# A change to a kernel

A Trainium2 kernel in raw Bass. Each change is traced through the code before it is run; then its result is given, and at the end why.

## The inputs

From the reference program:

~~~python
kernel_name = 'mk_xattn_seq_d2_seqx_r8_a4de69'
~~~

The reference program's inputs, by name, type and shape:

~~~text
x: float32 [4, 256, 256]
ctx_1024: float32 [4, 512, 128]
mask_BxS2_bk0: bool [4, 512]
L0_xattn_W_mem: float32 [256, 128]
L0_xattn_W_gate: float32 [256, 512]
L0_xattn_b_gate: float32 [256]
L0_xattn_norm_w: float32 [256]
L1_xattn_ln_q_g: float32 [256]
L1_xattn_ln_q_b: float32 [256]
L1_xattn_Wq: float32 [256, 1024]
L1_xattn_Wkv: float32 [128, 2048]
L1_xattn_Wo: float32 [1024, 256]
L1_xattn_attn_gate: float32 [1]
L1_xattn_ln_ff_g: float32 [256]
L1_xattn_ln_ff_b: float32 [256]
L1_xattn_W1: float32 [256, 1024]
L1_xattn_W2: float32 [1024, 256]
L1_xattn_ff_gate: float32 [1]
~~~

## The kernel

This version passes the check below. Parts that the changes do not touch are left out, as marked.

~~~python
from contextlib import ExitStack
import concourse.bass as bass
from concourse import mybir
F32 = mybir.dt.float32
F32R = mybir.dt.float32r
BF16 = mybir.dt.bfloat16
U8 = mybir.dt.uint8
I32 = mybir.dt.int32
ALU = mybir.AluOpType
ACT = mybir.ActivationFunctionType
AX_X = mybir.AxisListType.X
P = 128
BANK = 512
HI, LO = 0, 1
MASKED = -(2.0 ** 100)
RMS_EPS = 1e-6
LN_EPS = 1e-5
WARM_UP = 8
PROLOGUE = (
    ("wmem",), ("xT", 0), ("ctxT", 0), ("y", 0), ("scores", "ctx", 0, 0), ("exp", "ctx", 0, 0), ("ctxT", 2),
    ("ctxT", 1), ("norm", "ctx", 0, 0), ("weights",), ("spread", "ctx", 0, 0), ("mask",), ("ctxT", 3), ("u", 0),
    ("k", "hot", 0), ("splitq", 0), ("k", "hot", 3), ("gate", 0), ("k", "hot", 1), ("fuse", 0), ("rms", 0),
# ... lines 23 to 27 left out
STEADY = (
# ... lines 29 to 33 left out
LAST_BUT_ONE = (
# ... lines 35 to 39 left out
LAST = (
# ... lines 41 to 45 left out
LATE_VALUES = {(0, 0): (2,), (2, 3): (3,)}
TAIL = (
# ... lines 48 to 53 left out
def gated_attention_block(nc, x, ctx_in, mask, w_mem, w_gate, b_gate, norm_w, lnq_g, lnq_b, wq, wkv, wo,
                          attn_gate, lnf_g, lnf_b, w1, w2, ff_gate, out):
    B, N, D = x.shape
    M, E = ctx_in.shape[1:]
    INNER = wq.shape[1]
    FF = w1.shape[1]
    DH = 64
    H = INNER // DH
    T = N // P
    KT = M // P
    K = D // P
    PAIRS = H // 2
    FM = FF // P
    HOT = KT - 1
# ... lines 68 to 70 left out
        def between(b, slot):
            table = STEADY if b + 2 < B else LAST_BUT_ONE if b + 1 < B else LAST
            for stages in table[slot]:
                placed = []
                for st in stages:
                    if st[1] == "ctx":
                        placed.append((st[0], "ctx", b + st[2], 0))
                    elif st[0] in ("x2hat", "h2T", "split1", "split2"):
                        placed.append(st)
                    else:
                        placed.append((st[0], b + st[1]) + st[2:])
                yield placed
# ... lines 83 to 108 left out
                if projected:
                    yield ("wo", *projected)
                yield from first
                yield ("norm", "head", b, u)
                yield from before
                if held:
                    yield ("av", *held)
                    if (held[1] + 1) % nt == 0:
                        owed = (held[0], held[1] // nt)
                yield from after
                if projected and projected[1] == 3:
                    yield ("ln2", projected[0])
                held = (b, u)
        for st in TAIL:
            if st[0] == "spread":
                yield ("spread", "head", *held)
            elif st[0] == "av":
                yield ("av", *held)
            elif st[0] == "wo":
                if st[1] == 3 or owed:
                    yield ("wo", B - 1, st[1])
            else:
                yield st
    with ExitStack() as stack:
        def sb(name, shape, dt=F32):
            return stack.enter_context(nc.sbuf_tensor(name, shape, dt))
        def sem(name):
            return stack.enter_context(nc.semaphore(name))
        def psum(name, shape):
            return stack.enter_context(nc.psum_tensor(name, shape, F32))
        ident = sb("ident", [P, P])
        ones_rows = sb("ones_rows", [2, P])
        ones_bf = sb("ones_bf", [1, P], BF16)
        mask_u8 = sb("mask_u8", [1, B * M], U8)
        mask_bias = sb("mask_bias", [1, B * M], BF16)
        mask_tiles = sb("mask_tiles", [B * KT, P], U8)
        tile_any = sb("tile_any", [B * KT, 1])
        flag_work = sb("flag_work", [1, 4 * B])
        short_flag = sb("short_flag", [1, 1], I32)
        x_sb = sb("x_sb", [P, B * T, D])
        ctx_start = nc.sbuf_base
        ctx_sb = sb("ctx_sb", [P, B * KT, E])
        ctxT = sb("ctxT", [P, B, M])
        wmem_sb = sb("wmem_sb", [P, K, E])
        wmem_pair = sb("wmem_pair", [P, 2, K, E], F32R)
        gate_start = nc.sbuf_base
        gate_xT_pair = sb("gate_xT_pair", [P, 2, K, D], F32R)
        gate_mem_pair = sb("gate_mem_pair", [P, 2, 2 * D], F32R)
        ones_r = sb("ones_r", [2, P], F32R)
        bgate_hi = sb("bgate_hi", [2, D], F32R)
        bgate_parts = sb("bgate_parts", [2, D], F32R)
        normw_sb = sb("normw_sb", [P, D])
        ln_rows = sb("ln_rows", [P, 4, D])
        gates = sb("gates", [P, 4])
        half_pow = sb("half_pow", [P, T])
        stage = sb("stage", [P, 2048])
        wkv_sb = sb("wkv_sb", [P, 2 * INNER])
        wq_pair = sb("wq_pair", [P, 2, 2048], F32R)
        wo_pair = sb("wo_pair", [P, 2, 2048], F32R)
        th = sb("th", [P, T, D])
        fused = sb("fused", [P, T, D])
        xhat = sb("xhat", [P, T, D])
        xhT_pair = sb("xhT_pair", [P, 2, K, N], F32R)
        stats = sb("stats", [P, T, 6])
        mean_var = sb("mean_var", [P, T, 2])
        mean_var2 = sb("mean_var2", [P, B * T, 2])
        sumsq = sb("sumsq", [P, T])
        ms = sb("ms", [P, T])
        rms_r = sb("rms_r", [P, T])
        ve = sb("ve", [P, T])
        rstd = sb("rstd", [P, T])
        ve2 = sb("ve2", [P, B, T])
        rstd2 = sb("rstd2", [P, B, T])
        q_sb = sb("q_sb", [P, PAIRS, N])
        RING = 4
        neg_max = sb("neg_max", [P, RING, 4])
        row_sum = sb("row_sum", [P, RING, 4])
        row_rcp = sb("row_rcp", [P, RING, 4])
        expd = sb("expd", [P, RING, BANK])
        probs = sb("probs", [P, RING, BANK])
        probsT = sb("probsT", [P, 2, 4, N])
        oT_pair = sb("oT_pair", [P, 2, 2, 2, N], F32R)
        wgate_sb = probs[:, 2:4, :]
        gate_cT = th
        bgate_rows, bgate_lo = xhat[0:2, 0, :], xhat[0:2, 1, :]
        yT = sb("yT", [P, N])
        warm = yT[:, :].bitcast(BF16)
        uT_pair = sb("uT_pair", [P, 2, N], F32R)
        l0_start = nc.sbuf_base
        xT_pair = sb("xT_pair", [P, 2, K, N], F32R)
        ctx_probsT = sb("ctx_probsT", [P, KT, N])
        k_start = nc.sbuf_base
        k_split = sb("k_split", [P, PAIRS, KT, 2, P])
        v_sb = sb("v_sb", [P, KT, INNER])
        gelu_pair = nc.alloc_sbuf_tensor_at("gelu_pair", [P, FM, 2, 2 * N], F32R, offset=k_start)
        h2T_pair = nc.alloc_sbuf_tensor_at("h2T_pair", [P, 2, K, 2 * N], F32R, offset=l0_start)
        w1_parts = [nc.alloc_sbuf_tensor_at(n, [P, 2048], F32R, offset=at)
                    for n, at in (("w1_hi", ctx_start), ("w1_lo", gate_start))]
        bank = [psum(f"bank{i}", [P, BANK]) for i in range(8)]
        GEN, PROJ, SC, SPREAD, CONTEXT = bank[0:2], bank[2], bank[3:5], bank[5:7], bank[7]
        wq_p = wq_pair[:, :, :].rearrange("p h (k n) -> p h k n", k=K)
        w1_p = [part[:, :].rearrange("p (k n) -> p k n", k=K) for part in w1_parts]
        w2_p = wq_pair[:, :, :].rearrange("p h (i n) -> p h i n", n=D)
        wo_p = wo_pair[:, :, :].rearrange("p h (i n) -> p h i n", n=D)
        x_in = [sem(f"x_in{b}") for b in range(B)]
        ctx_arrived = [sem("ctx_first_in"), sem("ctx_rest_in")]
        w_in = {n: sem(f"{n}_in") for n in ("mask", "wmem", "wgate", "bgate", "normw", "ln", "gates", "wkv",
                                            "wq", "wo", "w1", "w2")}
        const_ready = sem("const_ready")
        flag_ready = sem("flag_ready")
        warm_ready = sem("warm_ready")
        flag_step = sem("flag_step")
        pool_step = sem("pool_step")
        gates_ready = sem("gates_ready")
        out_done = sem("out_done")
        pe = {k: sem(f"pe_{k}") for k in ("xT", "ctxT", "gatew", "gatem", "mask", "y", "scores", "spread",
                                          "u", "gate", "xhT", "k", "v", "q", "av", "wo", "h2T", "ff1", "ff2")}
        act = {k: sem(f"act_{k}") for k in ("xT", "y", "exp", "spread", "u", "tanh", "square", "xhT", "k", "v", "o",
                                            "h2T", "gelu", "geluhi", "wsplit", "gatew", "wmem", "bgate", "mask")}
        dve = {k: sem(f"dve_{k}") for k in ("xT", "u", "ctxT", "gatew", "wmem", "bgate", "negmax", "rcp", "spread",
                                            "gated", "ms", "ve", "xhat", "xhT", "k", "v", "q", "o", "wo",
                                            "ve2", "x2hat", "h2T", "gelu", "out", "wsplit", "mask")}
        pool = {k: sem(f"pool_{k}") for k in ("rms", "rstd", "probs", "rstd2", "wsplit", "scaled", "affine")}
        PRO = list(PROLOGUE)
        plans = {nt: PRO + list(body(nt)) for nt in (1, KT)}
        def counts(nt):
            seen, place = {}, {}
            for st in plans[nt]:
                seen[st[0]] = seen.get(st[0], 0) + 1
                place[st] = seen[st[0]]
            return place
        class Path:
            def __init__(self, nt):
                self.nt = nt
                self.plan = plans[nt]
                self.at = counts(nt)
                self.units = 4 * nt
                self.heads = 4 // nt
                self.uses = []
                self.use, last_use, turn = {}, {}, 0
                for at, st in enumerate(self.plan):
# ... lines 250 to 261 left out
            def bank(self, st, i=0):
                return self.uses[self.use[(st, i)]][0]
            def bank_free(self, st, i=0):
                before = self.uses[self.use[(st, i)]][1]
                return self.was_read(*before) if before else []
            def was_read(self, old, j):
                c = self.at[old]
                return {
                    "xT": [(dve["xT"], c)], "ctxT": [(dve["ctxT"], c)], "weights": [(dve["gatew"], j + 1)],
                    "tiles": [(flag_ready, 1)],
                    "y": [(act["y"], c)], "u": [(dve["u"], c)], "gate": [(dve["gated"], T * (c - 1) + j + 1)],
                    "xhT": [(dve["xhT"], c)], "k": [(dve["k"], c), (act["k"], c)],
                    "v": [(act["v"], (c + 1) // 2)] if c % 2 else [(dve["v"], c // 2)],
                    "q": [(dve["q"], c)], "h2T": [(dve["h2T"], c)],
                    "ff1": [(act["gelu"], c)], "ff2": [(dve["out"], c)],
                }[old[0]]
            def score_no(self, kind, b, u, t):
                return T * (self.at[("scores", kind, b, u)] - 1) + t
            @staticmethod
            def split_no(st):
                return 2 * ("splitq", "splito", "split1", "split2").index(st[0]) + st[1] + 1
            def last_unit(self, pair):
                return (2 * pair + 1) // self.heads
            def quads(self, b, u):
                return 4 * b + (u + 1) // self.nt
            def keys_of(self, b):
                return "hot" if self.nt == 1 else b
        paths = {nt: Path(nt) for nt in (1, KT)}
        def cols_of(st):
            return slice(st[1] * 1024, (st[1] + 1) * 1024)
        def split_matmul(bank_ap, lhs, rhs, start, stop):
            for n, (a, c) in enumerate(((HI, HI), (HI, LO), (LO, HI))):
                last = nc.tensor.matmul(bank_ap, lhs(a), rhs(c), start=start and n == 0, stop=stop and n == 2)
            return last
        def spread_to(eng, path, st, t):
            kind, b, u = st[1:]
            if kind == "ctx":
                if b:
                    eng.wait_ge(pe["u"], b)
                return ctx_probsT[:, :, t * P:(t + 1) * P]
            unit = b * path.units + u
            if unit >= 2:
                eng.wait_ge(pe["av"], unit - 1)
            return probsT[:, unit % 2, :, t * P:(t + 1) * P]
        def x2hat_buf(b):
            return xhat if b % 2 else fused
        def mem_view(part):
            return gate_mem_pair[:, part, D:2 * D].rearrange("e (p k) -> e k p", k=K)
        def mem_bank(bank_ap):
            return bank_ap[:, 0:D].rearrange("e (k p) -> e k p", k=K)
        block = stack.enter_context(nc.Block())
        @block.sync
        def _(sp):
            def load(dst, src, s):
                sp.dma_start(dst, src).then_inc(s, 16)
            def load_x(b):
                load(x_sb[:, b * T:(b + 1) * T, :], x[b].rearrange("(t p) d -> p t d", p=P), x_in[b])
            load_x(0)
            load(wmem_sb[:, :, :], w_mem.rearrange("(p k) e -> p k e", k=K), w_in["wmem"])
            load(wgate_sb, w_gate.rearrange("(k p) f -> p k f", p=P), w_in["wgate"])
            load(bgate_rows, b_gate.rearrange("(a d) -> a d", a=1).to_broadcast([2, D]), w_in["bgate"])
            load(ctx_sb[:, KT:B * KT, :], ctx_in[1:B].rearrange("b (t p) e -> p (b t) e", p=P), ctx_arrived[1])
            load(wkv_sb[:, :], wkv, w_in["wkv"])
            load(mask_tiles[:, :], mask.rearrange("b (t n) -> (b t) n", n=P), w_in["mask"])
            load(mask_u8[:, :], mask.rearrange("(a b) m -> a (b m)", a=1), w_in["mask"])
            load(stage[:, :].rearrange("p (k n) -> p k n", k=K), wq.rearrange("(p k) n -> p k n", k=K), w_in["wq"])
            load_x(1)
            load(normw_sb[:, :], norm_w.rearrange("(a d) -> a d", a=1).to_broadcast([P, D]), w_in["normw"])
            with nc.allow_non_contiguous_dma(reason="single values"):
                for i, v in enumerate((attn_gate, ff_gate)):
                    load(gates[:, i:i + 1], v.rearrange("(a c) -> a c", a=1).to_broadcast([P, 1]), w_in["gates"])
            for i, v in enumerate((lnq_g, lnq_b, lnf_g, lnf_b)):
                load(ln_rows[:, i, :], v.rearrange("(a d) -> a d", a=1).to_broadcast([P, D]), w_in["ln"])
            for b in range(2, B):
                load_x(b)
            sp.wait_ge(act["wsplit"], 2)
            sp.wait_ge(dve["wsplit"], 2)
            load(stage[:, :].rearrange("p (i n) -> p i n", n=D), wo.rearrange("(i p) n -> p i n", p=P), w_in["wo"])
            sp.wait_ge(act["wsplit"], 4)
            sp.wait_ge(pool["wsplit"], 2)
            load(stage[:, :].rearrange("p (k n) -> p k n", k=K), w1.rearrange("(p k) n -> p k n", k=K), w_in["w1"])
            sp.wait_ge(act["wsplit"], 6)
            sp.wait_ge(dve["wsplit"], 4)
            load(stage[:, :].rearrange("p (i n) -> p i n", n=D), w2.rearrange("(i p) n -> p i n", p=P), w_in["w2"])
            for b in range(B):
                for t in range(T):
                    sp.wait_ge(dve["out"], b * T + t + 1)
                    sp.dma_start(out[b, t * P:(t + 1) * P, :], x_sb[:, b * T + t, :]).then_inc(out_done, 16)
            sp.wait_ge(out_done, 16 * B * T)
        @block.gpsimd
        def _(gp):
            nc.gpsimd.memset(ident[:, :], 0.0).then_inc(pool_step, 1)
            nc.gpsimd.memset(ones_rows[:, :], 1.0).then_inc(const_ready, 1)
            nc.gpsimd.memset(ones_bf[:, :], 1.0).then_inc(const_ready, 1)
            gp.wait_ge(pool_step, 1)
            nc.gpsimd.affine_select(out=ident[:, :], in_=ident[:, :], compare_op=ALU.not_equal, fill=1.0, base=0,
                                    pattern=[[-1, P]], channel_multiplier=1).then_inc(const_ready, 1)
            nc.gpsimd.memset(half_pow[:, :], -0.5).then_inc(const_ready, 1)
            nc.gpsimd.memset(k_split[0:DH, :, :, 1, :], 0.0).then_inc(const_ready, 1)
            gp.wait_ge(const_ready, 5)
            nc.gpsimd.memset(k_split[DH:P, :, :, 0, :], 0.0).then_inc(const_ready, 1)
            def run(path, plan):
                for st in plan:
                    c = path.at[st]
                    if st[0] == "norm":
                        for t in range(T):
                            n = path.score_no(*st[1:], t)
                            r, hb = n % RING, (path.heads if st[1] == "head" else 1)
                            gp.wait_ge(dve["rcp"], n + 1)
                            if n >= RING:
                                gp.wait_ge(pe["spread"], n - RING + 1)
                            nc.gpsimd.tensor_tensor(
                                probs[:, r, :].rearrange("p (h k) -> p h k", h=hb),
                                expd[:, r, :].rearrange("p (h k) -> p h k", h=hb),
                                row_rcp[:, r, 0:hb].rearrange("p (h k) -> p h k", k=1).to_broadcast(
                                    [P, hb, BANK // hb]),
                                ALU.mult).then_inc(pool["probs"], 1)
                    elif st[0] == "rms":
                        gp.wait_ge(dve["ms"], c)
                        if c > 1:
                            gp.wait_ge(dve["ve"], c - 1)
                        nc.gpsimd.tensor_tensor(rms_r[:, :], ms[:, :], half_pow[:, :], ALU.pow
                                                ).then_inc(pool["rms"], 1)
                    elif st[0] == "ln1":
                        gp.wait_ge(dve["ve"], c)
                        if c > 1:
                            gp.wait_ge(dve["xhat"], c - 1)
                        nc.gpsimd.tensor_tensor(rstd[:, :], ve[:, :], half_pow[:, :], ALU.pow
                                                ).then_inc(pool["rstd"], 1)
                    elif st[0] == "ln2":
                        gp.wait_ge(dve["ve2"], c)
                        nc.gpsimd.tensor_tensor(rstd2[:, st[1], :], ve2[:, st[1], :], half_pow[:, :], ALU.pow
                                                ).then_inc(pool["rstd2"], 1)
                    elif st[0] in ("xhat", "x2hat"):
                        ln = 0 if st[0] == "xhat" else 2
                        n = path.at[st] if ln == 0 else B + path.at[st]
                        gp.wait_ge(dve[st[0]], c)
                        if n == 1:
                            gp.wait_ge(w_in["ln"], 64)
                        normed = x2hat_buf(st[1]) if ln else xhat
                        row = ln_rows[:, ln:ln + 2, :].rearrange("p (i a) d -> p i a d", a=1)
                        nc.gpsimd.tensor_tensor(normed[:, :, :], normed[:, :, :], row[:, 0].to_broadcast([P, T, D]),
                                                ALU.mult).then_inc(pool["scaled"], 1)
                        gp.wait_ge(pool["scaled"], n)
                        nc.gpsimd.tensor_tensor(normed[:, :, :], normed[:, :, :], row[:, 1].to_broadcast([P, T, D]),
                                                ALU.add).then_inc(pool["affine"], 1)
                    elif st[0] == "splito":
                        gp.wait_ge(act["wsplit"], path.split_no(st))
                        nc.gpsimd.tensor_tensor(wo_pair[:, LO, cols_of(st)], stage[:, cols_of(st)],
                                                wo_pair[:, HI, cols_of(st)].bitcast(F32), ALU.subtract
                                                ).then_inc(pool["wsplit"], 1)
            gp.wait_ge(const_ready, 6)
            run(paths[1], PRO)
            gp.wait_ge(flag_ready, 1)
            short = gp.value_load(short_flag[0:1, 0:1], min_val=0, max_val=1)
            with gp.If(short == 1):
                run(paths[1], paths[1].plan[len(PRO):])
            with gp.Else():
                run(paths[KT], paths[KT].plan[len(PRO):])
        @block.scalar
        def _(sc):
            sc.dma_start(ctx_sb[:, 0:KT, :], ctx_in[0].rearrange("(t p) e -> p t e", p=P)).then_inc(ctx_arrived[0], 16)
            def run(path, plan):
                for st in plan:
                    kind, c = st[0], path.at[st]
                    if kind == "xT":
                        b = st[1]
                        sc.wait_ge(pe["xT"], c)
                        if b:
                            sc.wait_ge(pe["gate"], T * b)
                        nc.scalar.copy(xT_pair[:, HI, :, :], path.bank(st)[:, :].rearrange("p (k n) -> p k n", k=K)
                                       ).then_inc(act["xT"], 1)
                    elif kind == "mask":
                        sc.wait_ge(w_in["mask"], 32)
                        nc.scalar.activation(mask_bias[:, :], mask_u8[:, :], ACT.Copy, scale=-MASKED, bias=MASKED
                                             ).then_inc(act["mask"], 1)
                    elif kind == "wmem":
                        sc.wait_ge(w_in["wmem"], 16)
                        nc.scalar.copy(wmem_pair[:, HI, :, :], wmem_sb[:, :, :]).then_inc(act["wmem"], 1)
                    elif kind == "weights":
                        sc.wait_ge(pe["gatew"], 1)
                        nc.scalar.copy(gate_xT_pair[:, HI, :, :],
                                       path.bank(st, 0)[:, :].rearrange("p (k n) -> p k n", k=K)
                                       ).then_inc(act["gatew"], 1)
                        sc.wait_ge(pe["gatew"], 3)
                        nc.scalar.copy(mem_view(HI), mem_bank(path.bank(st, 2))).then_inc(act["gatew"], 1)
                        sc.wait_ge(pe["gatem"], 1)
                        nc.scalar.copy(gate_mem_pair[:, HI, 0:D], path.bank(st, 3)[:, 0:D]).then_inc(act["gatew"], 1)
                        sc.wait_ge(w_in["bgate"], 16)
                        nc.scalar.copy(bgate_hi[:, :], bgate_rows).then_inc(act["bgate"], 1)
                    elif kind == "ln1" and c == 1:
                        sc.wait_ge(w_in["gates"], 32)
                        nc.scalar.activation(gates[:, 2:4], gates[:, 0:2], ACT.Tanh).then_inc(gates_ready, 1)
                    elif kind == "y":
                        sc.wait_ge(pe["y"], c)
                        if c > 1:
                            sc.wait_ge(pe["scores"], path.score_no("ctx", st[1] - 1, 0, T - 1) + 1)
                        nc.scalar.activation(yT[:, :], path.bank(st)[:, 0:N], ACT.Copy, scale=D ** -0.5
                                             ).then_inc(act["y"], 1)
                    elif kind == "exp":
                        for t in range(T):
                            n = path.score_no(*st[1:], t)
                            r, hb = n % RING, (path.heads if st[1] == "head" else 1)
                            sc.wait_ge(dve["negmax"], n + 1)
                            if n >= RING:
                                sc.wait_ge(pool["probs"], n - RING + 1)
                            w = BANK // hb
                            for h in range(hb):
                                last = nc.scalar.activation(
                                    expd[:, r, h * w:(h + 1) * w], SC[n % 2][:, h * w:(h + 1) * w], ACT.Exp,
                                    bias=neg_max[:, r, h:h + 1], accum_out=row_sum[:, r, h:h + 1])
                            last.then_inc(act["exp"], 1)
                    elif kind == "spread":
# ... lines 475 to 484 left out
                    elif kind == "gate":
                        for t in range(T):
                            sc.wait_ge(pe["gate"], T * (c - 1) + t + 1)
                            if c > 1:
                                sc.wait_ge(act["square"], c - 1)
                            nc.scalar.activation(th[:, t, :], path.bank(st, t)[:, 0:D], ACT.Tanh, scale=0.5
                                                 ).then_inc(act["tanh"], 1)
                    elif kind == "fuse":
# ... lines 493 to 524 left out
                    elif kind == "splitq":
                        sc.wait_ge(w_in["wq"], 16)
                        nc.scalar.activation(wq_pair[:, HI, cols_of(st)], stage[:, cols_of(st)], ACT.Copy,
                                             scale=DH ** -0.5).then_inc(act["wsplit"], 1)
                    elif kind == "splito":
                        sc.wait_ge(w_in["wo"], 16)
# ... lines 531 to 564 left out
            sc.wait_ge(const_ready, 1)
            nc.scalar.copy(ones_r[:, :], ones_rows[:, :]).then_inc(act["bgate"], 1)
            run(paths[1], PRO)
            sc.wait_ge(flag_ready, 1)
# ... lines 569 to 574 left out
        def _(ve_):
            def chain(ins):
                flag_count[0] += 1
                ins.then_inc(flag_step, 1)
                ve_.wait_ge(flag_step, flag_count[0])
            flag_count = [0]
            def tile_stats(b):
                for t in range(T):
                    last = nc.vector.bn_stats(stats[:, t, :], x_sb[:, b * T + t, :])
                chain(last)
            def aggregate(dst, at):
                for t in range(T):
                    last = nc.vector.bn_aggr(dst[:, at + t, :], stats[:, t, :])
                chain(last)
            def run(path, plan):
                for st in plan:
# ... lines 591 to 594 left out
                                                path.bank(st)[:, :].rearrange("p (k n) -> p k n", k=K),
                                                xT_pair[:, HI, :, :].bitcast(F32), ALU.subtract
                                                ).then_inc(dve["xT"], 1)
                    elif kind == "u":
                        ve_.wait_ge(act["u"], c)
                        nc.vector.tensor_tensor(uT_pair[:, LO, :], path.bank(st)[:, 0:N],
                                                uT_pair[:, HI, :].bitcast(F32), ALU.subtract).then_inc(dve["u"], 1)
                    elif kind == "ctxT":
                        ve_.wait_ge(pe["ctxT"], c)
                        nc.vector.tensor_copy(ctxT[:, st[1], :], path.bank(st)[:, :]).then_inc(dve["ctxT"], 1)
                    elif kind == "weights":
                        ve_.wait_ge(act["gatew"], 1)
                        nc.vector.tensor_tensor(gate_xT_pair[:, LO, :, :],
                                                path.bank(st, 0)[:, :].rearrange("p (k n) -> p k n", k=K),
                                                gate_xT_pair[:, HI, :, :].bitcast(F32), ALU.subtract
                                                ).then_inc(dve["gatew"], 1)
                        ve_.wait_ge(pe["gatew"], 2)
                        nc.vector.tensor_copy(gate_cT[:, :, :],
                                              path.bank(st, 1)[:, :].rearrange("p (k n) -> p k n", k=K)
                                              ).then_inc(dve["gatew"], 1)
                        ve_.wait_ge(act["gatew"], 2)
                        nc.vector.tensor_tensor(mem_view(LO), mem_bank(path.bank(st, 2)),
                                                mem_view(HI).bitcast(F32), ALU.subtract).then_inc(dve["gatew"], 1)
                        ve_.wait_ge(act["gatew"], 3)
                        nc.vector.tensor_tensor(gate_mem_pair[:, LO, 0:D], path.bank(st, 3)[:, 0:D],
                                                gate_mem_pair[:, HI, 0:D].bitcast(F32), ALU.subtract
                                                ).then_inc(dve["gatew"], 1)
                        ve_.wait_ge(act["bgate"], 2)
                        chain(nc.vector.tensor_tensor(bgate_lo, bgate_rows, bgate_hi[:, :].bitcast(F32),
                                                      ALU.subtract))
                        chain(nc.vector.tensor_scalar(bgate_lo, bgate_lo, ident[0:2, 1:2], None, ALU.mult))
                        nc.vector.scalar_tensor_tensor(bgate_parts[:, :], bgate_hi[:, :].bitcast(F32),
                                                       ident[0:2, 0:1], bgate_lo, ALU.mult, ALU.add
                                                       ).then_inc(dve["bgate"], 1)
                    elif kind == "mask":
                        ve_.wait_ge(w_in["mask"], 32)
                        nc.vector.reduce_max(tile_any[:, :], mask_tiles[:, :], AX_X).then_inc(dve["mask"], 1)
                    elif kind == "flag":
                        ve_.wait_ge(pe["mask"], 1)
                        any_v = path.bank(("tiles",))[0:1, 0:B * KT].rearrange("a (b t) -> a b t", t=KT)
                        chain(nc.vector.reduce_max(flag_work[:, 0:B], any_v[:, :, 0:HOT], AX_X))
                        chain(nc.vector.tensor_scalar(flag_work[:, B:2 * B], flag_work[:, 0:B], -1.0, 1.0,
                                                      ALU.mult, ALU.add))
                        chain(nc.vector.tensor_tensor(flag_work[:, 2 * B:3 * B], flag_work[:, B:2 * B],
                                                      any_v[:, :, HOT], ALU.mult))
                        nc.vector.tensor_reduce(short_flag[:, :], flag_work[:, 2 * B:3 * B], AX_X, ALU.min
                                                ).then_inc(flag_ready, 1)
                    elif kind == "wmem":
                        ve_.wait_ge(act["wmem"], 1)
                        nc.vector.tensor_tensor(wmem_pair[:, LO, :, :], wmem_sb[:, :, :],
                                                wmem_pair[:, HI, :, :].bitcast(F32), ALU.subtract
                                                ).then_inc(dve["wmem"], 1)
                    elif kind == "scores":
                        for t in range(T):
                            n = path.score_no(*st[1:], t)
                            r, hb = n % RING, (path.heads if st[1] == "head" else 1)
                            ve_.wait_ge(pe["scores"], n + 1)
                            nc.vector.tensor_reduce(neg_max[:, r, 0:hb],
                                                    SC[n % 2][:, :].rearrange("p (h k) -> p h k", h=hb),
                                                    AX_X, ALU.max, negate=True).then_inc(dve["negmax"], 1)
                    elif kind == "norm":
                        for t in range(T):
                            n = path.score_no(*st[1:], t)
# ... lines 658 to 812 left out
            with ve_.Else():
                flag_count[0] = before
                run(paths[KT], paths[KT].plan[len(PRO):])
        @block.tensor
        def _(te):
            def free(path, st, i=0):
                for s, v in path.bank_free(st, i):
                    te.wait_ge(s, v)
            def run(path, plan):
                for st in plan:
                    kind, c = st[0], path.at[st]
                    if kind == "xT":
# ... lines 825 to 827 left out
                        for k in range(K):
                            for t in range(T):
                                last = nc.tensor.transpose(path.bank(st)[:, k * N + t * P:k * N + (t + 1) * P],
                                                           x_sb[:, b * T + t, k:D:K], ident[:, :])
                        last.then_inc(pe["xT"], 1)
                    elif kind == "ctxT":
# ... lines 834 to 836 left out
                        for j in range(KT):
                            last = nc.tensor.transpose(path.bank(st)[:, j * P:(j + 1) * P], ctx_sb[:, b * KT + j, :],
                                                       ident[:, :])
                        last.then_inc(pe["ctxT"], 1)
                    elif kind == "weights":
                        te.wait_ge(w_in["wgate"], 16)
                        for i in range(2):
                            free(path, st, i)
                            for k in range(K):
                                for dt in range(K):
                                    last = nc.tensor.transpose(
                                        path.bank(st, i)[:, k * D + dt * P:k * D + (dt + 1) * P],
                                        wgate_sb[:, dt, i * D + k:(i + 1) * D:K], ident[:, :])
                            last.then_inc(pe["gatew"], 1)
                        free(path, st, 2)
                        for k in range(K):
                            last = nc.tensor.transpose(path.bank(st, 2)[:, k * P:(k + 1) * P], wmem_sb[:, k, :],
                                                       ident[:, :])
                        last.then_inc(pe["gatew"], 1)
                        te.wait_ge(dve["gatew"], 2)
                        free(path, st, 3)
                        for k in range(K):
                            last = nc.tensor.matmul(path.bank(st, 3)[:, 0:D], wmem_sb[:, k, :], gate_cT[:, k, :],
                                                    start=k == 0, stop=k == K - 1)
                        last.then_inc(pe["gatem"], 1)
                    elif kind == "tiles":
                        te.wait_ge(dve["mask"], 1)
                        free(path, st)
                        nc.tensor.matmul(path.bank(st)[0:1, 0:B * KT], tile_any[:, :], ident[0:B * KT, 0:B * KT],
                                         start=True, stop=True).then_inc(pe["mask"], 1)
                    elif kind == "y":
                        if c == 1:
                            te.wait_ge(dve["wmem"], 1)
                        te.wait_ge(dve["xT"], c)
                        free(path, st)
                        for k in range(K):
                            last = split_matmul(path.bank(st)[:, 0:N], lambda a: wmem_pair[:, a, k, :],
                                                lambda a: xT_pair[:, a, k, :], k == 0, k == K - 1)
                        last.then_inc(pe["y"], 1)
                    elif kind == "scores":
                        what, b, u = st[1:]
                        for t in range(T):
                            n = path.score_no(what, b, u, t)
                            if n >= 2:
                                te.wait_ge(act["exp"], n - 1)
                            toks = slice(t * P, (t + 1) * P)
                            if what == "ctx":
                                if t == 0:
                                    te.wait_ge(act["y"], path.at[("y", b)])
                                    te.wait_ge(dve["ctxT"], path.at[("ctxT", b)])
                                last = nc.tensor.matmul(SC[n % 2][:, :], yT[:, toks], ctxT[:, b, :],
                                                        start=True, stop=True)
                            else:
                                if path.nt == 1:
                                    kept = mask_bias[0:1, b * M + HOT * P:b * M + (HOT + 1) * P]
                                    bias = kept.rearrange("a (h k) -> a h k", h=1).to_broadcast([1, 4, P])
                                    nc.tensor.matmul(SC[n % 2][:, :].rearrange("p (h k) -> p h k", h=4),
                                                     ones_bf[0:1, :], bias, start=True, stop=False)
                                else:
                                    nc.tensor.matmul(SC[n % 2][:, :], ones_bf[0:1, :],
                                                     mask_bias[0:1, b * M:(b + 1) * M], start=True, stop=False)
                                if t == 0:
                                    te.wait_ge(dve["q"], path.at[("q", b, (u * path.heads) // 4)])
                                    if u == 0:
                                        keys = path.at[("k", path.keys_of(b), PAIRS - 1)]
                                        te.wait_ge(act["k"], keys)
                                        te.wait_ge(dve["k"], keys)
                                        te.wait_ge(const_ready, 6)
                                if path.nt == 1:
                                    for i in range(2):
                                        last = nc.tensor.matmul(
                                            SC[n % 2][:, i * 2 * P:(i + 1) * 2 * P], q_sb[:, 2 * u + i, toks],
                                            k_split[:, 2 * u + i, b, :, :], start=False, stop=i == 1)
                                else:
                                    last = nc.tensor.matmul(
                                        SC[n % 2][:, :].rearrange("p (s k) -> p s k", s=KT), q_sb[:, u // 2, toks],
                                        k_split[:, u // 2, :, u % 2, :], start=False, stop=True)
                            last.then_inc(pe["scores"], 1)
                    elif kind == "spread":
                        for t in range(T):
                            n = path.score_no(*st[1:], t)
                            te.wait_ge(pool["probs"], n + 1)
                            if n >= 2:
                                te.wait_ge((act, dve)[t]["spread"], n // 2)
                            for j in range(4):
                                last = nc.tensor.transpose(SPREAD[n % 2][:, j * P:(j + 1) * P],
                                                           probs[:, n % RING, j * P:(j + 1) * P], ident[:, :])
                            last.then_inc(pe["spread"], 1)
                    elif kind == "u":
                        b = st[1]
                        m = path.at[("spread", "ctx", b, 0)]
                        te.wait_ge(act["spread"], m)
                        te.wait_ge(dve["spread"], m)
                        free(path, st)
                        for j in range(KT):
                            last = nc.tensor.matmul(path.bank(st)[:, 0:N], ctx_sb[:, b * KT + j, :],
                                                    ctx_probsT[:, j, :], start=j == 0, stop=j == KT - 1)
                        last.then_inc(pe["u"], 1)
                    elif kind == "gate":
# ... lines 936 to 939 left out
                        for t in range(T):
# ... lines 941 to 943 left out
                            split_matmul(out_b[:, :], lambda a: uT_pair[:, a, toks], lambda a: gate_mem_pair[:, a, :],
                                         True, False)
                            nc.tensor.matmul(out_b[:, 0:D], ones_r[:, :], bgate_parts[:, :], start=False, stop=False)
                            for k in range(K):
                                last = split_matmul(out_b[:, 0:D], lambda a: xT_pair[:, a, k, toks],
                                                    lambda a: gate_xT_pair[:, a, k, :], False, k == K - 1)
                            last.then_inc(pe["gate"], 1)
                    elif kind in ("xhT", "h2T"):
# ... lines 952 to 954 left out
                        for k in range(K):
                            for t in range(T):
                                last = nc.tensor.transpose(path.bank(st)[:, k * N + t * P:k * N + (t + 1) * P],
                                                           normed[:, t, k:D:K], ident[:, :])
                        last.then_inc(pe[kind], 1)
                    elif kind == "k":
# ... lines 961 to 964 left out
                        free(path, st)
                        keys = ctxT[:, :, HOT * P:M] if b == "hot" else ctxT[:, b, :]
                        nc.tensor.matmul(
                            path.bank(st)[:, :].rearrange("p (s n) -> p s n", s=KT) if b == "hot"
                            else path.bank(st)[:, :],
                            wkv_sb[:, pair * P:(pair + 1) * P], keys, start=True, stop=True).then_inc(pe["k"], 1)
                    elif kind == "v":
                        b, s, h = st[1:]
                        free(path, st)
                        keys = ctxT[:, s, HOT * P:M] if b == "hot" else ctxT[:, b, s * P:(s + 1) * P]
                        nc.tensor.matmul(path.bank(st)[:, :], keys,
                                         wkv_sb[:, INNER + h * BANK:INNER + (h + 1) * BANK],
                                         start=True, stop=True).then_inc(pe["v"], 1)
                    elif kind == "q":
                        b, j = st[1:]
# ... lines 980 to 991 left out
                    elif kind == "av":
# ... lines 993 to 1008 left out
                        if path.nt == 1:
                            for h in range(4):
                                head, half = 4 * u + h, h % 2
                                last = nc.tensor.matmul(
                                    CONTEXT[half * DH:(half + 1) * DH, (h // 2) * N:(h // 2 + 1) * N],
                                    v_sb[:, b, head * DH:(head + 1) * DH], probsT[:, unit % 2, h, :],
                                    start=True, stop=True)
                        else:
                            half, col = u % 2, (u % 4) // 2
                            for s in range(KT):
                                last = nc.tensor.matmul(
                                    CONTEXT[half * DH:(half + 1) * DH, col * N:(col + 1) * N],
                                    v_sb[:, s, u * DH:(u + 1) * DH], probsT[:, unit % 2, s, :],
# ... lines 1022 to 1064 left out
            for _ in range(WARM_UP):
                nc.tensor.matmul(CONTEXT[:, :], warm[:, 0:P], warm[:, :], start=True, stop=True)
            te.wait_ge(const_ready, 3)
            run(paths[1], PRO)
# ... lines 1069 to 1075 left out
_INS = ['x', 'ctx_1024', 'mask_BxS2_bk0', 'L0_xattn_W_mem', 'L0_xattn_W_gate', 'L0_xattn_b_gate', 'L0_xattn_norm_w',
        'L1_xattn_ln_q_g', 'L1_xattn_ln_q_b', 'L1_xattn_Wq', 'L1_xattn_Wkv', 'L1_xattn_Wo', 'L1_xattn_attn_gate',
        'L1_xattn_ln_ff_g', 'L1_xattn_ln_ff_b', 'L1_xattn_W1', 'L1_xattn_W2', 'L1_xattn_ff_gate']
def kernel(**inputs):
# ... lines 1080 to 1082 left out
    from concourse.bass_utils import run_bass_kernel_spmd as _run
    nc = _bacc.Bacc("TRN2", target_bir_lowering=False, num_devices=1)
    arrays, args = {}, []
    for name in _INS:
        a = _np.ascontiguousarray(inputs[name])
        arrays[f"in_{name}_dram"] = a
        args.append(nc.dram_tensor(f"in_{name}_dram", a.shape, _mybir.dt.from_np(a.dtype), kind="ExternalInput").ap())
    shape = inputs['x'].shape
    args.append(nc.dram_tensor("out_0_dram", shape, _mybir.dt.float32, kind="ExternalOutput").ap())
# ... lines 1092 to 1095 left out
~~~

## The check

Each version is built for the chip and then run in the instruction-level simulator with its race detector on. The run must end, and the outputs must be finite and agree with the reference within bounds. A version can fail by a data race, a semaphore race, a deadlock, NaN or inf, wrong values, a read of memory that it has not written, or a refusal by the build. The simulator fills memory that was never written with NaN and refuses most reads of bytes that still belong to an earlier tile.

## Change 1, to the kernel above

~~~diff
--- before.py
+++ after.py
@@ -137,10 +137,10 @@
         def psum(name, shape):
             return stack.enter_context(nc.psum_tensor(name, shape, F32))
         ident = sb("ident", [P, P])
-        ones_rows = sb("ones_rows", [2, P])
-        ones_bf = sb("ones_bf", [1, P], BF16)
+        ones_rows = sb("ones_rows", [P, P])
+        ones_bf = sb("ones_bf", [P, P], BF16)
         mask_u8 = sb("mask_u8", [1, B * M], U8)
-        mask_bias = sb("mask_bias", [1, B * M], BF16)
+        mask_bias = sb("mask_bias", [P, B * M], BF16)
         mask_tiles = sb("mask_tiles", [B * KT, P], U8)
         tile_any = sb("tile_any", [B * KT, 1])
         flag_work = sb("flag_work", [1, 4 * B])
@@ -154,9 +154,9 @@
         gate_start = nc.sbuf_base
         gate_xT_pair = sb("gate_xT_pair", [P, 2, K, D], F32R)
         gate_mem_pair = sb("gate_mem_pair", [P, 2, 2 * D], F32R)
-        ones_r = sb("ones_r", [2, P], F32R)
+        ones_r = sb("ones_r", [P, P], F32R)
         bgate_hi = sb("bgate_hi", [2, D], F32R)
-        bgate_parts = sb("bgate_parts", [2, D], F32R)
+        bgate_parts = sb("bgate_parts", [P, D], F32R)
         normw_sb = sb("normw_sb", [P, D])
         ln_rows = sb("ln_rows", [P, 4, D])
         gates = sb("gates", [P, 4])
@@ -215,6 +215,7 @@
         w_in = {n: sem(f"{n}_in") for n in ("mask", "wmem", "wgate", "bgate", "normw", "ln", "gates", "wkv",
                                             "wq", "wo", "w1", "w2")}
         const_ready = sem("const_ready")
+        rows_cleared = sem("rows_cleared")
         flag_ready = sem("flag_ready")
         warm_ready = sem("warm_ready")
         flag_step = sem("flag_step")
@@ -357,6 +358,8 @@
             nc.gpsimd.affine_select(out=ident[:, :], in_=ident[:, :], compare_op=ALU.not_equal, fill=1.0, base=0,
                                     pattern=[[-1, P]], channel_multiplier=1).then_inc(const_ready, 1)
             nc.gpsimd.memset(half_pow[:, :], -0.5).then_inc(const_ready, 1)
+            nc.gpsimd.memset(bgate_parts[:, :].bitcast(F32), 0.0).then_inc(rows_cleared, 1)
+            nc.gpsimd.memset(mask_bias[:, :], 0.0).then_inc(rows_cleared, 1)
             nc.gpsimd.memset(k_split[0:DH, :, :, 1, :], 0.0).then_inc(const_ready, 1)
             gp.wait_ge(const_ready, 5)
             nc.gpsimd.memset(k_split[DH:P, :, :, 0, :], 0.0).then_inc(const_ready, 1)
@@ -433,7 +436,8 @@
                                        ).then_inc(act["xT"], 1)
                     elif kind == "mask":
                         sc.wait_ge(w_in["mask"], 32)
-                        nc.scalar.activation(mask_bias[:, :], mask_u8[:, :], ACT.Copy, scale=-MASKED, bias=MASKED
+                        sc.wait_ge(rows_cleared, 2)
+                        nc.scalar.activation(mask_bias[0:1, :], mask_u8[:, :], ACT.Copy, scale=-MASKED, bias=MASKED
                                              ).then_inc(act["mask"], 1)
                     elif kind == "wmem":
                         sc.wait_ge(w_in["wmem"], 16)
@@ -623,7 +627,8 @@
                         chain(nc.vector.tensor_tensor(bgate_lo, bgate_rows, bgate_hi[:, :].bitcast(F32),
                                                       ALU.subtract))
                         chain(nc.vector.tensor_scalar(bgate_lo, bgate_lo, ident[0:2, 1:2], None, ALU.mult))
-                        nc.vector.scalar_tensor_tensor(bgate_parts[:, :], bgate_hi[:, :].bitcast(F32),
+                        ve_.wait_ge(rows_cleared, 1)
+                        nc.vector.scalar_tensor_tensor(bgate_parts[0:2, :], bgate_hi[:, :].bitcast(F32),
                                                        ident[0:2, 0:1], bgate_lo, ALU.mult, ALU.add
                                                        ).then_inc(dve["bgate"], 1)
                     elif kind == "mask":
@@ -888,13 +893,13 @@
                                                         start=True, stop=True)
                             else:
                                 if path.nt == 1:
-                                    kept = mask_bias[0:1, b * M + HOT * P:b * M + (HOT + 1) * P]
-                                    bias = kept.rearrange("a (h k) -> a h k", h=1).to_broadcast([1, 4, P])
+                                    kept = mask_bias[:, b * M + HOT * P:b * M + (HOT + 1) * P]
+                                    bias = kept.rearrange("a (h k) -> a h k", h=1).to_broadcast([P, 4, P])
                                     nc.tensor.matmul(SC[n % 2][:, :].rearrange("p (h k) -> p h k", h=4),
-                                                     ones_bf[0:1, :], bias, start=True, stop=False)
+                                                     ones_bf[:, :], bias, start=True, stop=False)
                                 else:
-                                    nc.tensor.matmul(SC[n % 2][:, :], ones_bf[0:1, :],
-                                                     mask_bias[0:1, b * M:(b + 1) * M], start=True, stop=False)
+                                    nc.tensor.matmul(SC[n % 2][:, :], ones_bf[:, :],
+                                                     mask_bias[:, b * M:(b + 1) * M], start=True, stop=False)
                                 if t == 0:
                                     te.wait_ge(dve["q"], path.at[("q", b, (u * path.heads) // 4)])
                                     if u == 0:
~~~

### Trace

1. The hunks in order.
 - `ones_rows` goes from [2, P] to [P, P], `ones_bf` from [1, P] to [P, P] and `mask_bias` from [1, B*M] to [P, B*M].
 - `ones_r` goes from [2, P] to [P, P] and `bgate_parts` from [2, D] to [P, D], both F32R.
 - A semaphore `rows_cleared` is added.
 - GpSimd gains a memset of `bgate_parts` through a `bitcast(F32)` view and a memset of `mask_bias`, each adding 1 to `rows_cleared`.
 - ScalarE's "mask" stage waits for 2 and writes `mask_bias[0:1, :]`.
 - VectorE's "weights" stage waits for 1 and writes `bgate_parts[0:2, :]`.
 - The TensorE mask matmuls read all 128 rows of `ones_bf` and `mask_bias`. The gate's bias matmul is textually unchanged, but its `[:, :]` operands now have 128 rows.

2. Space and aliases. Only dim 0 grows. Bytes per partition stay the same: `ones_rows` 512, `ones_bf` 256, `ones_r` 512, `bgate_parts` 4*D. SBUF is allocated by bytes per partition, so `ctx_start`, `gate_start`, `l0_start` and `k_start` do not move. With D = 256 and K = 2, `w1_lo` at `gate_start` takes 2048*4 = 8192 bytes. `gate_xT_pair` takes 2*2*256*4 = 4096 and `gate_mem_pair` 2*512*4 = 4096. The alias ends exactly where `ones_r` begins, so the new rows 2..127 of `ones_r` and `bgate_parts` lie under no alias.

3. Who writes rows 2..127 of `ones_r`? `nc.scalar.copy(ones_r[:, :], ones_rows[:, :])` now covers 128 rows, and its source is `memset(ones_rows[:, :], 1.0)`, also 128 rows. ScalarE waits `const_ready` >= 1. The first increment is that memset's; the next comes from the following memset on the same engine. Each of the eight cores takes its share of one instruction and then the next, and an increment needs all eight, so the first increment belongs to `ones_rows`. The copy's increment on `act["bgate"]` is the first, and the one after `bgate_hi` is the second. VectorE waits for 2 before `bgate_parts`, so `dve["bgate"]` covers both operands for a reader that waits on it. The gate stage's opening TensorE lines are left out.

4. Pool counts. `const_ready` runs: `ones_rows` 1, `ones_bf` 2, `affine_select` 3, `half_pow` 4, `k_split[0:DH]` 5, `k_split[DH:P]` 6. The two added memsets touch another semaphore, so the waits for 3, 5 and 6 keep their meaning. `rows_cleared` goes to 1 after `bgate_parts` and to 2 after `mask_bias`. Both come from one engine in that order, so a wait for 1 cannot be met by the wrong memset.

5. Can the new waits close a cycle? The only wait in front of the added memsets is `pool_step` >= 1, met by the first `ident` memset. Nothing from ScalarE or VectorE is required before them. Both `rows_cleared` values arrive at the start of the run, whichever stage asks first, so there is no deadlock.

6. Overlapping writes. Rows 0 and 1 of `bgate_parts` are written by GpSimd and then by VectorE. `ve_.wait_ge(rows_cleared, 1)` stands directly before the `scalar_tensor_tensor`. Row 0 of `mask_bias` is written by GpSimd and then by ScalarE after `sc.wait_ge(rows_cleared, 2)`. Neither pair races. The preceding `chain` on `bgate_lo` still has its `flag_step` wait, so the second read of `bgate_lo` is ordered too.

7. Are rows 1..127 of `mask_bias` safe for TensorE? The memset precedes `rows_cleared` 2, which precedes the activation, which precedes `act["mask"]`. A TensorE wait on `act["mask"]` therefore orders the zero rows with row 0. That wait is not in the printed scores branch; the lines around the end of the prologue are left out. Row 0 already needed it, and the new rows hang on the same link. `ones_bf` is complete at `const_ready` 2, and TensorE waits for 3 before any stage.

8. Values. The mask product becomes 1*mask_bias[0] + 127 terms of 1*0. Row 0 holds 0 or -2^100, both finite in bf16, so the sum is unchanged. For nt = 1 the view [P, 1, 128] broadcasts to [P, 4, 128], 512 output columns or one bank. For nt = 4 the slice has M = 512 columns. The b = 0 hot slice is 384:512. Each matmul with `start=True` still opens the bank. The bias product becomes hi + lo + 126 zeros, with the lower row selected by `ident[0:2, 1:2]`. No NaN can enter from a memset row. Arithmetic gives no failure.

9. Operand legality. Stationary [128, 128] against moving [128, 256] or [128, 512] fits the array. The GpSimd memsets target SBUF and `mask_bias` is bf16. The activation's output and input are both [1, B*M], and the `scalar_tensor_tensor` operands all have two rows from partition 0.

10. One operand needs a closer look: the type under which `bgate_parts` is produced. The matmul reads `ones_r[:, :]` and `bgate_parts[:, :]` as F32R. How do the other F32R operands get their bytes? `xT_pair`, `wmem_pair`, `uT_pair`, `gate_mem_pair` and `gate_xT_pair` are all written through their own F32R view, and `bitcast(F32)` appears only where they are read, as in `xT_pair[:, HI, :, :].bitcast(F32)`. The constant `ones_r` is the telling case: 1.0 needs no rounding, yet the code memsets the F32 tensor `ones_rows` and then spends a ScalarE copy to produce `ones_r` as F32R.

11. The new line `nc.gpsimd.memset(bgate_parts[:, :].bitcast(F32), 0.0)` does the opposite. It is the only printed line in which an F32R matmul operand is written as plain F32. Rows 2..127 then reach the matmul with no F32R-typed writer, since the VectorE write covers `bgate_parts[0:2, :]` alone. At run time the zeros are exact, so no wrong value follows. A build-time check that every producer of an F32R operand rounds to F32R would refuse this regardless of the value. The Trainium skill does not say whether such a check exists; the detour through `ones_rows` is code evidence that it does.

12. The companion change does not share this. `mask_bias` and `ones_bf` are BF16 and written as BF16, while `ones_r` keeps its rounding copy. The doubt is confined to the `bgate_parts` memset.

13. Weighing. Ordering, counts, space, shapes and numbers all close. The riskiest runtime access is TensorE's read of `bgate_parts` rows 2..127, closed by `ve_.wait_ge(rows_cleared, 1)` in front of the `dve["bgate"]` increment. The one place that stays open is the F32 memset feeding an F32R matmul, which would be met at build time, before any run. The forecast is a refusal by the build, with a pass as the alternative if the builder does not track the producers' type.

Verdict before the run: the build refuses it (chance of passing: 39 in 100).

### Result

The version passed the check. It also gave the right result on a Trainium2 chip.

## Why change 1 passed

A near version failed with a data race:

~~~text
RaceCondition: Serialization hazard (Pool instruction with Q7 core 0 writing SBUF partitions 64-79 then Pool instruction with Q7 core 4 writing SBUF partitions 64-79): the earlier instruction is Pool instruction #12 and engine Pool is only synchronized with Pool instructions through #11 when the current instruction issues; two Q7 cores both reading, or both writing, the same 16 SBUF partitions at the same time can corrupt data and hang the Pool engine (seen on trn2 hardware). Make the Pool engine wait for the earlier instruction's completion before it issues the current one.
Earlier instruction:
[cut]
~~~

From that version to this one:

~~~diff
--- before.py
+++ after.py
@@ -359,9 +359,9 @@
                                     pattern=[[-1, P]], channel_multiplier=1).then_inc(const_ready, 1)
             nc.gpsimd.memset(half_pow[:, :], -0.5).then_inc(const_ready, 1)
+            nc.gpsimd.memset(bgate_parts[:, :].bitcast(F32), 0.0).then_inc(rows_cleared, 1)
+            nc.gpsimd.memset(mask_bias[:, :], 0.0).then_inc(rows_cleared, 1)
             nc.gpsimd.memset(k_split[0:DH, :, :, 1, :], 0.0).then_inc(const_ready, 1)
             gp.wait_ge(const_ready, 5)
             nc.gpsimd.memset(k_split[DH:P, :, :, 0, :], 0.0).then_inc(const_ready, 1)
-            nc.gpsimd.memset(bgate_parts[:, :].bitcast(F32), 0.0).then_inc(rows_cleared, 1)
-            nc.gpsimd.memset(mask_bias[:, :], 0.0).then_inc(rows_cleared, 1)
             def run(path, plan):
                 for st in plan:
~~~

The weakest place is the order of the Pool memsets. `k_split[DH:P, ...]` starts at partition 64, so Q7 core 0 serves partitions 64-79. The added memsets of `bgate_parts` and `mask_bias` start at partition 0, so core 4 serves those partitions. The message states the rule: two cores must not both write the same 16 partitions unless Pool waits for the earlier instruction first.

Here both added memsets stand before `k_split[0:DH, ...]`. All three start at partition 0, so each core meets only its own partitions. Then `gp.wait_ge(const_ready, 5)` holds back the start-64 memset. The fifth increment belongs to `k_split[0:DH, ...]`. It needs all eight cores, and each takes instructions in order, so the added memsets are complete as well. `gp.wait_ge(const_ready, 6)` guards what follows.

The near version put the added memsets after the start-64 memset and before the wait for 6. Its message has core 0 and then core 4 writing 64-79, with #12 not waited for. The instruction texts are cut; the pair is likely `k_split[DH:P, ...]` and the full-height `bgate_parts` memset.

The added memsets of `bgate_parts` and `mask_bias` are ordered by `rows_cleared` before the later writes to those tensors, and the extra rows add products with zero. The version also gave the right result on the chip.

The trace in hindsight. Step 11 went wrong. It took `nc.gpsimd.memset(bgate_parts[:, :].bitcast(F32), 0.0)` for a likely build refusal, because the other F32R operands are written through their F32R view. No printed line, skill page or message states a refusal for such a producer, and this version built. Step 13 then ranked that guess above everything the trace had closed.

No step visited the overlap of Pool writers. Step 4 treated `const_ready` only as a count, and step 5 looked at the waits only for a cycle. Neither asked what `gp.wait_ge(const_ready, 5)` protects between `k_split[0:DH, ...]` and `k_split[DH:P, ...]`, which write disjoint partitions. That wait between disjoint writes was the printed clue that the start partition matters. Step 3 already had the needed fact, that an increment needs all eight cores in order, but used it only for `ones_rows`. The ordering, aliasing and arithmetic found in steps 2 to 9 stand.

To carry over. A consistent habit of dtype views in a kernel's copies and subtractions does not show that the build refuses a memset through another view.
